# A change to a kernel

A Trainium2 kernel in raw Bass. Each change is traced through the code before it is run; then its result is given, and at the end why.

## The inputs

From the reference program:

~~~python
kernel_name = 'mk_flamingo_gated_d2_seqx_r8_421dc9'
~~~

The reference program's inputs, by name, type and shape:

~~~text
x: float32 [4, 256, 256]
ctx_1024: float32 [4, 256, 128]
mask_BxS2_bf1: bool [4, 256]
g_xattn: float32 [2]
g_ffn: float32 [2]
L0_xattn_in_proj_w: float32 [256, 128]
L0_xattn_conv_w: float32 [256, 1, 4]
L0_xattn_conv_b: float32 [256]
L0_xattn_x_proj_w: float32 [40, 256]
L0_xattn_dt_proj_w: float32 [256, 8]
L0_xattn_dt_proj_b: float32 [256]
L0_xattn_A_log: float32 [256, 16]
L0_xattn_D: float32 [256]
L0_ffn_gate_w: float32 [64, 256]
L0_ffn_wg: float32 [64, 256, 96]
L0_ffn_wu: float32 [64, 256, 96]
L0_ffn_wd: float32 [64, 96, 256]
L1_xattn_Wq: float32 [256, 2048]
L1_xattn_Wk: float32 [128, 1024]
L1_xattn_Wv: float32 [128, 1024]
L1_xattn_Wo: float32 [2048, 256]
L1_ffn_w1: float32 [1024, 256]
L1_ffn_b1: float32 [1024]
L1_ffn_ln_g: float32 [1024]
L1_ffn_ln_b: float32 [1024]
L1_ffn_w2: float32 [256, 1024]
L1_ffn_b2: float32 [256]
~~~

## The kernel

This version passes the check below. Parts that the changes do not touch are left out, as marked.

~~~python
from contextlib import ExitStack
import concourse.bass as bass
from concourse import mybir
ALU = mybir.AluOpType
ACT = mybir.ActivationFunctionType
AX = mybir.AxisListType
F32 = mybir.dt.float32
F32R = mybir.dt.float32r
BF16 = mybir.dt.bfloat16
I32 = mybir.dt.int32
U32 = mybir.dt.uint32
U8 = mybir.dt.uint8
P = 128
class Chain:
    def __init__(self, engine, sem):
        self.engine, self.sem, self.base, self.n = engine, sem, 0, 0
    def step(self, ins):
        self.n += 1
        ins.then_inc(self.sem, 1)
    def wait(self, back=0):
        self.engine.wait_ge(self.sem, self.base + self.n - back)
    def link(self, ins):
        self.step(ins)
        self.wait()
B, L, H, DM = 4, 256, 256, 128
NT = B * L // P
NS, NCONV, DTR = 16, 4, 8
DT = H // P
E, K, CAP, I = 64, 8, 64, 96
SLOTS = E * CAP
NH, NKV, DH = 16, 8, 128
FI = 1024
FT = FI // P
EPS = 1e-5
MAGIC = 12582912.0
# ... lines 36 to 41 left out
def build_program(nc, t, out):
    with ExitStack() as ctx:
        mamba_scope = ExitStack()
        def sb(name, shape, dt=F32, scope=ctx):
            return scope.enter_context(nc.sbuf_tensor(name, shape, dt))
        def sem(name):
            return ctx.enter_context(nc.semaphore(name))
# ... lines 49 to 55 left out
        before = sb("before", [P, P], BF16)
        mhalf = sb("mhalf", [P, 8])
        x = sb("x", [P, NT, H])
        xn = sb("xn", [P, NT, H])
        ctxT = sb("ctxT", [P, B, PAD + L])
        ctx_tm = sb("ctx_tm", [P, NT, DM])
        gates = sb("gates", [P, 4])
        tg = sb("tg", [P, 4])
        stats = sb("stats", [P, NT, 6])
        mv = sb("mv", [P, NT, 2])
        ve = sb("ve", [P, NT])
        rstd = sb("rstd", [P, NT])
        idx_s = sb("idx_s", [P, NT * K], I32)
        idx_g = sb("idx_g", [P, NT * K], I32)
        wv = sb("wv", [P, NT * K])
        mbias = sb("mbias", [P, B, L], BF16)
        alive = sb("alive", [P, B])
        wgu = sb("wgu", [P, RING, 2, GROUP, 2 * I])
# ... lines 74 to 84 left out
        u = msb("u", [P, DT, B * L])
        dtv = msb("dtv", [P, DT, B * L])
        du = msb("du", [P, DT, B * L])
        sz = msb("sz", [P, NT, L])
        nmr = msb("nmr", [P, NT])
        split = msb("split", [P, B * L], BF16)
# ... lines 91 to 106 left out
        chosen = msb("chosen", [P, NT, E], BF16)
# ... lines 108 to 115 left out
        mk8 = msb("mk8", [P, B, L], U8)
# ... lines 117 to 124 left out
        rest = msb("rest", [P, B * L])
        dtlow = msb("dtlow", [P, B * L])
        sp = [msb(f"sp{k}", [P, B * L]) for k in range(4)]
# ... lines 128 to 130 left out
        w1T = sb("w1T", [P, 2, FI], BF16)
        w2T = sb("w2T", [P, FT, H], BF16)
        wmean = sb("wmean", [P, 2])
# ... lines 134 to 156 left out
        G = sb("G", [P, 2, K, H])
        xb = ebuf[:, 0:2 * H].rearrange("p (a h) -> p a h", a=2)
# ... lines 159 to 170 left out
        pr = sb("pr", [P, 2, 2, L])
        psum_ = sb("psum_", [P, 2, 2])
        pinv = sb("pinv", [P, 2, 2])
        pn = sb("pn", [P, 2, 2, L])
# ... lines 175 to 177 left out
        flat_b = wdn[:].rearrange("p a b c -> p (a b c)")
        hbuf = flat_a[:, 0:2 * FI].rearrange("p (a n) -> p a n", a=2)
        lng, lnb, b1v = (flat_a[:, k * FI:(k + 1) * FI] for k in (2, 3, 4))
        b2v = flat_b[:, 0:H]
        xq = flat_b[:, H:2 * H].bitcast(BF16)
        xqT = flat_b[:, 2 * H:3 * H].bitcast(BF16)
# ... lines 184 to 189 stand in the diff
        frm = sb("frm", [P, 2, 2])
        famax = sb("famax", [P, 2, 2])
# ... lines 192 to 197 stand in the diff
        d_scat = [sem("d_scat0"), sem("d_scat1")]
        consts_ready, zeros_ready = sem("consts_ready"), sem("zeros_ready")
        wink_ready = sem("wink_ready")
        ctxT_in_psum, winT_in_psum, smallT_in_psum = sem("ctxT_in_psum"), sem("winT_in_psum"), sem("smallT_in_psum")
        ctxT_ready, winT_ready, smallT_ready = sem("ctxT_ready"), sem("winT_ready"), sem("smallT_ready")
        conv_done, u_ready = sem("conv_done"), sem("u_ready")
# ... lines 204 to 208 left out
        ve_ready, rstd_ready = sem("ve_ready"), sem("rstd_ready")
        nmr_ready, tg_ready = sem("nmr_ready"), sem("tg_ready")
# ... lines 211 to 232 left out
        xn3_ready, xnT3_in_psum, xnT3_hi, xnT3_ready = (sem("xn3_ready"), sem("xnT3_in_psum"), sem("xnT3_hi"),
# ... lines 234 to 236 left out
        q_done, q_hi, q_ready = sem("q_done"), sem("q_hi"), sem("q_ready")
        s_done, s_masked, p_exp, p_inv, p_ready = (sem("s_done"), sem("s_masked"), sem("p_exp"), sem("p_inv"),
                                                   sem("p_ready"))
        pT_in_psum, pT_hi, pT_ready = sem("pT_in_psum"), sem("pT_hi"), sem("pT_ready")
        av_done, o_hi, o_ready, o_added = sem("av_done"), sem("o_hi"), sem("o_ready"), sem("o_added")
        x3_ready = sem("x3_ready")
# ... lines 243 to 252 stand in the diff
        def wait_count(engine, s, n):
            if not isinstance(n, int) or n > 0:
                engine.wait_ge(s, n)
        def bank(k):
            return ps[:, k, :]
        def cols(ap, a, b):
            return ap[:, a:b]
        @block.sync
        def _(sp_):
# ... lines 262 to 275 left out
            dma(x[:], t["x"].rearrange("b (c p) h -> p (b c) h", p=P)).then_inc(d_x, 16)
# ... lines 277 to 282 left out
            def weights(group, slot, wait):
                if wait is not None:
                    sp_.wait_ge(down_done, wait)
                es = slice(group * GROUP, group * GROUP + GROUP) if isinstance(group, int) else \
                    bass.ds(group * GROUP, GROUP)
                for k, name in enumerate(("L0_ffn_wg", "L0_ffn_wu")):
# ... lines 289 to 303 left out
            def rows(p, j, wait):
                if wait is not None:
                    sp_.wait_ge(xeT_in_psum, wait)
                at = slice(P * p, P * p + P) if isinstance(p, int) else bass.ds(P * p, P)
# ... lines 308 to 325 left out
            for dst, name in ((b1v, "L1_ffn_b1"), (lng, "L1_ffn_ln_g"), (lnb, "L1_ffn_ln_b"), (b2v, "L1_ffn_b2")):
                dma(dst, t[name].partition_broadcast(P)).then_inc(d_vec, 16)
            out_rows = out.rearrange("b (c p) h -> b p c h", p=P)
            with sp_.Fori(0, B) as b:
                sp_.wait_ge(f_out, b + 1)
                dma(out_rows[bass.ds(b, 1)].rearrange("a p c h -> (a p) c h"), yb).then_inc(d_out, 16)
            sp_.wait_ge(d_out, 16 * B)
# ... lines 333 to 336 left out
        def _(pool):
# ... lines 338 to 343 left out
            chain.wait()
            chain.link(nc.gpsimd.affine_select(out=ident[:], in_=ident[:], compare_op=ALU.not_equal, fill=1.0, base=0,
# ... lines 346 to 349 left out
            nc.gpsimd.memset(mhalf[:], -0.5).then_inc(consts_ready, 1)
            for part in (0, 64, 96):
                chain.link(nc.gpsimd.affine_select(out=picks[:], in_=picks[:], compare_op=ALU.not_equal, fill=1.0,
# ... lines 353 to 359 left out
            pool.wait_ge(ve_ready, 1)
            nc.gpsimd.tensor_tensor(rstd[:], ve[:], mhalf[:], ALU.pow).then_inc(rstd_ready, 1)
# ... lines 362 to 367 left out
            def scatter(hb, c, k):
                nc.gpsimd.indirect_dma_start(
                    xin, bass.IndirectOffsetOnAxis(ap=idx_s[:, c * K + k:c * K + k + 1], axis=0),
                    xn[:, c, :], None, bounds_check=SLOTS - 1, oob_is_err=False).then_inc(d_scat[hb], 16)
            def root(hb):
                pool.wait_ge(ve_ready, 2 + hb)
                nc.gpsimd.tensor_tensor(rstd[:, 4 * hb:4 * hb + 4], ve[:, 4 * hb:4 * hb + 4], mhalf[:, 0:4],
                                        ALU.pow).then_inc(rstd_ready, 1)
            pool.wait_ge(dt_ready, 1)
            pool.wait_ge(u_ready, 4)
            chain.link(nc.gpsimd.tensor_tensor(du[:, 0], dtv[:, 0], u[:, 0], ALU.mult))
# ... lines 379 to 395 left out
            for c in range(4, NT):
# ... lines 397 to 399 left out
            def put(p, j):
                pool.wait_ge(eo_ready, p + 1)
                at = slice(P * p, P * p + P) if isinstance(p, int) else bass.ds(P * p, P)
# ... lines 403 to 409 left out
            def gather(b, cc, k):
                if cc == 0 and k == 0:
                    pool.wait_ge(idx_here, b + 1)
                    nc.gpsimd.tensor_tensor(spare_pool[:], mhalf[:, 0:2], mhalf[:, 0:2], ALU.mult)
                nc.gpsimd.indirect_dma_start(
                    G[:, cc, k, :], None, eout,
                    bass.IndirectOffsetOnAxis(ap=idx_b[:, cc * K + k:cc * K + k + 1], axis=0),
                    bounds_check=SLOTS, oob_is_err=False).then_inc(d_gath[cc][2 * k // K], 16)
            def root3(b):
                pool.wait_ge(ve3_ready, b + 1)
                nc.gpsimd.tensor_tensor(rstd3[:], ve3[:], mhalf[:, 0:2], ALU.pow)\
                    .then_inc(rstd3_ready, 1)
            def normalise(b, h):
                i = NH * b + h
                pool.wait_ge(p_inv, i + 1)
                wait_count(pool, pT_in_psum, i - 1)
# ... lines 426 to 437 stand in the diff
                if last:
                    normalise(b, NH - 1)
            for cc in range(2):
                for k in range(K):
                    gather(0, cc, k)
            root3(0)
            attend(0, True, False)
# ... lines 445 to 456 stand in the diff
            roots(B - 1, 1)
        @block.scalar
        def _(act):
            chain = Chain(act, act_steps)
            A = nc.scalar.activation
            act.wait_ge(zeros_ready, 2)
            for k in range(2):
                act.wait_ge(ctxT_in_psum, k + 1)
                A(ctxT[:, 2 * k:2 * k + 2, PAD:], bank(k).rearrange("p (b l) -> p b l", b=2), ACT.Copy)\
                    .then_inc(ctxT_ready, 1)
            for d in range(DT):
                act.wait_ge(winT_in_psum, d + 1)
                A(winT[:, d], bank(2 + d).rearrange("p (k e) -> p k e", k=NCONV), ACT.Copy).then_inc(winT_ready, 1)
            act.wait_ge(d_small, 144)
            for d in range(DT):
                for hb in range(2):
                    act.wait_ge(conv_done, 2 * d + hb + 1)
                    A(u[:, d, 512 * hb:512 * hb + 512], bank(2 * d + hb), ACT.Silu,
                      bias=convb[:, d:d + 1]).then_inc(u_ready, 1)
            act.wait_ge(nmr_ready, 1)
            act.wait_ge(rstd_ready, 1)
            for c in range(NT):
                last = A(sz[:, c, :], x[:, c, :], ACT.Silu, scale=rstd[:, c:c + 1], bias=nmr[:, c:c + 1])
            act.wait_ge(xdbl_done, 2)
            xdbl = ps[:, 4:6, :].rearrange("p a b -> p (a b)")
            for rows in (slice(64, 128), slice(0, 32)):
                A(split[rows, :], xdbl[rows, :], ACT.Copy).then_inc(split_high, 1)
            A(tg[:], gates[:], ACT.Tanh).then_inc(tg_ready, 1)
            A(amat[:], alog[:], ACT.Exp).then_inc(a_exp, 1)
            for d in range(DT):
                act.wait_ge(dtraw_done, 2 * d + 2)
                chain.link(A(sp[2 * d][:], ps[:, 2 * d:2 * d + 2, :].rearrange("p a b -> p (a b)"), ACT.Abs,
                             bias=dtb[:, d:d + 1]))
                A(sp[2 * d + 1][:], sp[2 * d][:], ACT.Exp, scale=-1.0).then_inc(sp_exp, 1)
            for d in range(DT):
                act.wait_ge(sp_u, d + 1)
                A(dtv[:, d], sp[2 * d][:], ACT.Ln).then_inc(sp_ln, 1)
                A((rest, dtlow)[d][:], ps[:, 2 * d:2 * d + 2, :].rearrange("p a b -> p (a b)"), ACT.Relu,
                  bias=dtb[:, d:d + 1]).then_inc(sp_relu, 1)
# ... lines 496 to 498 left out
            def decay(hb, m, j):
                i, d = 32 * hb + 4 * m + j, j % 2
                wait_count(act, scanned, i - 1)
                A(bank(d).rearrange("p (b l) -> p b l", b=2)[:, :, 1:],
                  dtv[:, d, 512 * hb:512 * hb + 512].rearrange("p (b l) -> p b l", b=2)[:, :, 1:],
                  ACT.Exp, scale=amat[:, d, bass.ds(2 * m + j // 2, 1)]).then_inc(da_ready, 1)
            def copy_b(hb, m, k):
# ... lines 506 to 510 left out
                A(brow[:, k, :], bank(4 + k), ACT.Copy).then_inc(b_copied, 1)
# ... lines 512 to 516 left out
            for hb in range(2):
# ... lines 518 to 524 left out
                for k in range(2):
                    A(xnT[:, 2 * k:2 * k + 2].rearrange("p a b c -> p (a b c)"), bank(6 + k), ACT.Copy)\
                        .then_inc(xnT_ready, 1)
                act.wait_ge(lsub_ready, hb + 1)
                A(pexp[:], lsub[:], ACT.Exp).then_inc(pexp_ready, 1)
            for k in range(4):
                act.wait_ge(kvT_in_psum, k + 1)
                dst = (wkT, wvT)[k // 2]
                A(dst[:, 4 * (k % 2):4 * (k % 2) + 4, :].rearrange("p a b -> p (a b)"), bank(k), ACT.Copy)\
                    .then_inc(kvT_ready, 1)
            for g in range(NKV):
# ... lines 536 to 538 left out
                A(wqT[:, g % 2].rearrange("p a b -> p (a b)"), bank(4 + g % 2), ACT.Copy).then_inc(wqT_ready, 1)
                for k, dst in enumerate((mqk, nvo)):
                    act.wait_ge(mn_done, 2 * g + k + 1)
                    A(dst[0][:, 2 * g:2 * g + 2].rearrange("p a b c -> p (a b c)" if k == 0 else "p a b -> p (a b)"),
                      bank(6 - 4 * (g % 2) + k), ACT.Copy).then_inc(mn_hi, 1)
            def turn(p, j):
# ... lines 545 to 547 left out
                A(xeT[:, j % 2].rearrange("p a b -> p (a b)"), bank(j % 2)[:, 0:2 * P], ACT.Copy).then_inc(xeT_ready, 1)
            def gate(p, j):
# ... lines 550 to 552 left out
                A(sg[:, j % 2, :], ps[:, 2 + j % 2, 0:I], ACT.Silu).then_inc(sg_ready, 1)
            def turned_rows(p, j):
# ... lines 555 to 557 left out
                A(hT[:, j % 2, :], ps[0:I, 6 + j % 2, 0:P], ACT.Copy).then_inc(hT_ready, 1)
# ... lines 559 to 575 left out
            for k in range(4):
                act.wait_ge(wternT_in_psum, k + 1)
                dst = w1T[:, k, :] if k < 2 else w2T[:, 4 * k - 8:4 * k - 4, :].rearrange("p a b -> p (a b)")
                A(dst, bank(4 + k).bitcast(BF16), ACT.Copy).then_inc(wternT_ready, 1)
            def context_high(b):
                wait_count(act, s_done, NH * b)
                A(cT[0][:], ctxT[:, bass.ds(b, 1), PAD:].rearrange("p a l -> p (a l)"), ACT.Copy).then_inc(c_hi, 1)
            def context_rows_high(b):
                wait_count(act, av_done, NH * b)
                A(cS[0][:], ctx_tm[:, bass.ds(2 * b, 2), :], ACT.Copy).then_inc(c_hi, 1)
            def norm_high(b):
                act.wait_ge(xnT3_in_psum, b + 1)
                A(xnT3[0][:].rearrange("p a b -> p (a b)"), bank(0), ACT.Copy).then_inc(xnT3_hi, 1)
            def keep_x2(b):
                act.wait_ge(combined, 2 * b + 2)
                A(x[:, bass.ds(2 * b, 2), :], xb, ACT.Copy).then_inc(x2_kept, 1)
            def q_high(b, h):
# ... lines 593 to 595 left out
                A(qT[0][:, h % 2], bank(0)[:, 0:L], ACT.Copy).then_inc(q_hi, 1)
            def exps(b, h):
# ... lines 598 to 600 left out
                for tt in range(2):
                    last = A(pr[:, h % 2, tt, :], sneg[:, h % 2, tt, :], ACT.Exp, scale=-1.0,
                             bias=smin[:, h % 2, tt:tt + 1], accum_out=psum_[:, h % 2, tt:tt + 1])
                last.then_inc(p_exp, 1)
            def pT_high(b, h):
# ... lines 606 to 608 left out
                A(pT[0][:, h % 2].rearrange("p a b -> p (a b)"), bank(3 + h % 2), ACT.Copy).then_inc(pT_hi, 1)
            def o_high(b, h):
# ... lines 611 to 613 left out
                A(oT[0][:, h % 2], bank(5)[:, 0:L], ACT.Copy).then_inc(o_hi, 1)
# ... lines 615 to 639 left out
            with act.Fori(1, B - 1) as b:
                attend(b, False, False)
            attend(B - 1, False, True)
            def gelu_silu(b):
                act.wait_ge(f_h, b + 1)
                for k in range(2):
# ... lines 646 to 659 stand in the diff
            turned(0)
            gelu_silu(0)
            with act.Fori(0, B - 1) as b:
                turned(b + 1)
                squares(b)
                gelu_silu(b + 1)
            squares(B - 1)
        @block.tensor
        def _(pe):
# ... lines 669 to 712 left out
            def spread(hb, row, to, s):
                pick = sel[:, bass.ds(row, 1), :].rearrange("p a m -> p (a m)")
# ... lines 715 to 732 left out
            for hb in range(2):
# ... lines 734 to 757 left out
                for c in range(4):
                    pe.wait_ge(xn_ready, 4 * hb + c + 1)
                    for d in range(2):
                        last = pe.transpose(ps[:, 6 + c // 2, H * (c % 2) + P * d:H * (c % 2) + P * d + P],
                                            xn[:, 4 * hb + c, P * d:P * d + P], ident[:])
# ... lines 763 to 780 left out
            for k in range(4):
                src = (wk, wvv)[k // 2]
                for j in range(4):
                    at = P * (4 * (k % 2) + j)
                    last = pe.transpose(ps[:, k, P * j:P * j + P], src[:, at:at + P], ident[:])
# ... lines 786 to 870 left out
            for k in range(4):
                if k % 2 == 0:
                    pe.wait_ge(wtern_ready, k // 2 + 1)
                for j in range(8):
                    if k < 2:
                        src, at = wtern[:, H * j + P * k:H * j + P * k + P], P * j
                    else:
                        src = wtern[:, FI * (j % 2) + P * (4 * (k - 2) + j // 2):][:, 0:P]
                        at = H * (j // 2) + P * (j % 2)
                    last = pe.transpose(bank(4 + k).bitcast(BF16)[:, at:at + P], src, identb[:])
# ... lines 881 to 885 left out
            def turn_xn3(b):
# ... lines 887 to 891 left out
                for j in range(2):
                    for cc in range(2):
                        last = pe.transpose(ps[:, 0, L * j + P * cc:L * j + P * cc + P],
                                            xn[:, cc, P * j:P * j + P], ident[:])
                last.then_inc(xnT3_in_psum, 1)
# ... lines 897 to 915 left out
            def turn_p(b, h):
# ... lines 917 to 919 left out
                for st in range(2):
                    for tt in range(2):
                        last = pe.transpose(ps[:, 3 + h % 2, L * st + P * tt:L * st + P * tt + P],
                                            pn[:, h % 2, tt, P * st:P * st + P], ident[:])
# ... lines 924 to 961 left out
            with pe.Fori(1, B - 1) as b:
                attend(b, False, False)
            attend(B - 1, False, True)
            def into(b):
                pe.wait_ge(f_q, b + 1)
                for k in range(2):
                    for j in range(2):
                        last = pe.transpose(bank(0).bitcast(BF16)[:, H * k + P * j:H * k + P * j + P],
                                            xq[:, H * k + P * j:H * k + P * j + P], identb[:])
# ... lines 971 to 978 left out
            def out_of(b):
                for k in range(2):
                    pe.wait_ge(f_hq, 2 * b + k + 1)
                    for j in range(FT):
                        at = FI * k + P * j
                        last = pe.transpose(bank(5 + k).bitcast(BF16)[:, P * j:P * j + P], hq[:, at:at + P], identb[:])
                    last.then_inc(f_hqT_in_psum, 1)
                for k in range(2):
                    pe.wait_ge(f_hqT, 2 * b + k + 1)
                    for j in range(FT):
                        at = FI * k + P * j
# ... lines 990 to 992 left out
            pe.wait_ge(x3_ready, B)
            into(0)
            with pe.Fori(0, B - 1) as b:
                into(b + 1)
                out_of(b)
            out_of(B - 1)
        @block.vector
        def _(dve):
# ... lines 1001 to 1003 left out
            V.memset(ctxT[:, :, 0:PAD], 0.0).then_inc(zeros_ready, 1)
            chain.step(V.memset(xpT[:], 0.0))
            chain.step(V.memset(split[32:64, :], 0.0))
            dve.wait_ge(d_win, 32)
            for d in range(DT):
# ... lines 1009 to 1014 stand in the diff
            small = ps[:, 4, 0:DT * n_x].rearrange("p (d r) -> p d r", d=DT)
            for at in (0, 64, 96):
                V.tensor_copy(xpT[:, :, at:at + 2 * NS], small[:, :, DTR:])
            V.tensor_copy(xpT[:, :, 32:32 + DTR], small[:, :, 0:DTR])
# ... lines 1019 to 1034 stand in the diff
            V.tensor_scalar(mbias[:], mbias[:], -1.0, -MASKED, ALU.add, ALU.mult).then_inc(mask_ready, 1)
            dve.wait_ge(xdbl_done, 2)
            xdbl = ps[:, 4:6, :].rearrange("p a b -> p (a b)")
            V.tensor_copy(dtlow[32:32 + DTR, :], xdbl[32:32 + DTR, :]).then_inc(dtlow_ready, 1)
            dve.wait_ge(split_high, 2)
            chain.link(V.tensor_tensor(rest[64:128, :], xdbl[64:128, :], split[64:128, :], ALU.subtract))
            chain.link(V.tensor_copy(split[64:128, :], rest[64:128, :]))
            chain.link(V.tensor_tensor(rest[96:128, :], rest[96:128, :], split[96:128, :], ALU.subtract))
# ... lines 1043 to 1045 left out
            for d in range(DT):
                dve.wait_ge(sp_exp, d + 1)
                V.tensor_scalar(sp[2 * d][:], sp[2 * d + 1][:], 1.0, None, ALU.add).then_inc(sp_u, 1)
            for d in range(DT):
                dve.wait_ge(sp_u, d + 1)
                chain.link(V.scalar_tensor_tensor(sp[2 * d + 1][:], sp[2 * d][:], -1.0, sp[2 * d + 1][:],
                                                  ALU.add, ALU.subtract))
                dve.wait_ge(sp_ln, d + 1)
                chain.link(V.tensor_tensor(dtv[:, d], dtv[:, d], sp[2 * d + 1][:], ALU.subtract))
                dve.wait_ge(sp_relu, d + 1)
                V.tensor_tensor(dtv[:, d], dtv[:, d], (rest, dtlow)[d][:], ALU.add).then_inc(dt_ready, 1)
# ... lines 1057 to 1065 left out
            def scan(hb, m, j):
# ... lines 1067 to 1075 left out
                V.tensor_tensor_scan(hst[:, j, :], bank(j % 2), dbu[:, j, :], 0.0, ALU.mult, ALU.add)\
# ... lines 1077 to 1094 left out
            for hb in range(2):
# ... lines 1096 to 1104 left out
                for d in range(DT):
                    chain.step(V.scalar_tensor_tensor(yz[:, d, :], u[:, d, 512 * hb:512 * hb + 512],
                                                      dskip[:, d:d + 1], bank(2 + d), ALU.mult, ALU.add))
                chain.wait()
# ... lines 1109 to 1116 left out
                for b in range(2):
                    part = half[:, 512 * b:512 * b + 512]
                    chain.step(V.scalar_tensor_tensor(part, bank(4 + b), tg[:, 0:1], part, ALU.mult, ALU.add))
                chain.wait()
                for c in range(4 * hb, 4 * hb + 4):
                    last = V.bn_stats(stats[:, c, :], x[:, c, :])
                    chain.step(last)
                chain.wait()
                for c in range(4 * hb, 4 * hb + 4):
                    chain.step(V.bn_aggr(mv[:, c, :], stats[:, c, :]))
                chain.wait()
                V.tensor_scalar(ve[:, 4 * hb:4 * hb + 4], mv[:, 4 * hb:4 * hb + 4, 1], EPS, None, ALU.add)\
                    .then_inc(ve_ready, 1)
                V.tensor_copy(wsum[:, 0:1], tg[:, 0:1]).then_inc(x1_ready, 1)
                dve.wait_ge(rstd_ready, 2 + hb)
                for c in range(4 * hb, 4 * hb + 4):
                    V.tensor_scalar(xn[:, c, :], x[:, c, :], mv[:, c, 0:1], rstd[:, c:c + 1],
                                    ALU.subtract, ALU.mult).then_inc(xn_ready, 1)
                dve.wait_ge(logits_ready, hb + 1)
                logits = ps[:, 4, 0:4 * E].rearrange("p (c e) -> p c e", c=4)
                chain.link(V.tensor_reduce(nmax[:], logits, AX.X, ALU.max))
                V.tensor_tensor(lsub[:], logits, nmax[:].unsqueeze(2).to_broadcast([P, 4, E]), ALU.subtract)\
# ... lines 1139 to 1142 left out
                chain.wait()
# ... lines 1144 to 1146 left out
                chain.wait()
# ... lines 1148 to 1150 left out
                chain.step(V.tensor_reduce(wsum[:], top8[:], AX.X, ALU.add))
                chain.wait()
                chain.link(V.reciprocal(wsum[:], wsum[:]))
# ... lines 1154 to 1158 left out
                chain.step(V.tensor_tensor(slotv[:], pos, iota_slot[:].unsqueeze(1).to_broadcast([P, 4, E]), ALU.add))
                chain.wait()
                chain.link(V.tensor_tensor(slotv[:], slotv[:], over[:], ALU.add))
                for c in range(6):
# ... lines 1163 to 1165 left out
                    if 1 <= c < 5:
                        chain.wait(back=1 if c < 4 else 0)
                        chain.step(V.tensor_reduce(slotk[:, c - 1, :], hot[:, c - 1], AX.X, ALU.add))
                    if c > 1:
                        chain.wait(back=2 if c < 4 else 1 if c < 5 else 0)
# ... lines 1171 to 1175 left out
                chain.wait()
                chain.step(V.tensor_tensor(keep[:], keep[:], top8[:], ALU.mult))
                V.tensor_copy(idx_g[:, span], slotg[:].rearrange("p c k -> p (c k)"))
                chain.wait()
                V.tensor_tensor(wv[:, span].rearrange("p (c k) -> p c k", c=4), keep[:],
                                wsum[:].unsqueeze(2).to_broadcast([P, 4, K]), ALU.mult).then_inc(idx_ready, 1)
            for g in range(NKV):
                for k, dst in enumerate((mqk, nvo)):
                    dve.wait_ge(mn_hi, 2 * g + k + 1)
                    shape = "p a b c -> p (a b c)" if k == 0 else "p a b -> p (a b)"
                    V.tensor_tensor(dst[1][:, 2 * g:2 * g + 2].rearrange(shape), bank(6 - 4 * (g % 2) + k),
                                    dst[0][:, 2 * g:2 * g + 2].rearrange(shape).bitcast(F32), ALU.subtract)\
# ... lines 1188 to 1211 left out
            def hold():
                V.memset(spare[:, 0:1], 0.0)
            def add_choice(b, cc, k):
                c = 2 * b + cc
                w = wv[:, bass.ds(c * K + k, 1)]
                if k % (K // 2) == 0:
                    dve.wait_ge(d_gath[cc][2 * k // K], 8 * K * (b + 1))
                if k == 0:
                    last = V.tensor_scalar(G[:, cc, 0, :], G[:, cc, 0, :], w, None, ALU.mult)
                else:
                    dve.wait_ge(comb_steps, 8 * c + k)
                    last = V.scalar_tensor_tensor(G[:, cc, 0, :], G[:, cc, k, :], w, G[:, cc, 0, :],
                                                  ALU.mult, ALU.add)
                last.then_inc(comb_steps, 1)
            def add_experts(b, cc):
                c = 2 * b + cc
                xc = x[:, bass.ds(c, 1), :].rearrange("p a h -> p (a h)")
# ... lines 1229 to 1231 left out
                V.scalar_tensor_tensor(xb[:, cc, :], G[:, cc, 0, :], tg[:, 2:3], xc, ALU.mult, ALU.add)\
                    .then_inc(combined, 1)
                dve.wait_ge(combined, c + 1)
                V.bn_stats(stats[:, cc, :], xb[:, cc, :]).then_inc(ln_steps, 1)
                dve.wait_ge(ln_steps, 2 * c + 1)
                hold()
                V.bn_aggr(mv[:, cc, :], stats[:, cc, :]).then_inc(ln_steps, 1)
                if cc == 1:
                    dve.wait_ge(ln_steps, 4 * b + 4)
                    V.tensor_scalar(ve3[:], mv[:, 0:2, 1], EPS, None, ALU.add)\
                        .then_inc(ve3_ready, 1)
            def next_indices(b):
                V.tensor_copy(idx_b[:], idx_g[:, bass.ds(2 * b * K, 2 * K)]).then_inc(idx_here, 1)
            def norm3(b):
# ... lines 1246 to 1248 left out
                else:
                    dve.wait_ge(xnT3_in_psum, b)
                for cc in range(2):
                    last = V.tensor_scalar(xn[:, cc, :], xb[:, cc, :], mv[:, cc, 0:1], rstd3[:, cc:cc + 1],
                                           ALU.subtract, ALU.mult)
                last.then_inc(xn3_ready, 1)
            def low(dst, src, hi, s):
                V.tensor_tensor(dst, src, hi.bitcast(F32), ALU.subtract).then_inc(s, 1)
            def batch_mask(b):
                wait_count(dve, s_masked, NH * b)
                V.tensor_copy(mb[:], mbias[:, bass.ds(b, 1), :].rearrange("p a l -> p (a l)")).then_inc(mb_ready, 1)
            def context_low(b):
                dve.wait_ge(c_hi, 2 * b + 1)
                low(cT[1][:], ctxT[:, bass.ds(b, 1), PAD:].rearrange("p a l -> p (a l)"), cT[0][:], c_ready)
            def context_rows_low(b):
                dve.wait_ge(c_hi, 2 * b + 2)
                low(cS[1][:].rearrange("p a b -> p (a b)"),
                    ctx_tm[:, bass.ds(2 * b, 2), :].rearrange("p a b -> p (a b)"),
# ... lines 1267 to 1276 left out
            def masked(b, h):
# ... lines 1278 to 1282 left out
                hold()
                for tt in range(2):
                    last = V.tensor_tensor_reduce(sneg[:, h % 2, tt, :], ps[:, 1 + h % 2, L * tt:L * tt + L], mb[:],
                                                  -(DH ** -0.5), 3e38, ALU.add, ALU.min,
                                                  accum_out=smin[:, h % 2, tt:tt + 1])
                last.then_inc(s_masked, 1)
            def inverse(b, h):
# ... lines 1290 to 1292 left out
                V.reciprocal(pinv[:, h % 2, :], psum_[:, h % 2, :]).then_inc(inv_steps, 1)
                dve.wait_ge(inv_steps, i + 1)
                V.tensor_scalar(pinv[:, h % 2, :], pinv[:, h % 2, :], alive[:, bass.ds(b + h // NH, 1)], None,
# ... lines 1296 to 1305 left out
                wait_count(dve, o_added, i - 1)
                low(oT[1][:, h % 2], bank(5)[:, 0:L], oT[0][:, h % 2], o_ready)
            def add_attention(b):
                dve.wait_ge(o_added, NH * b + NH)
                dve.wait_ge(x2_kept, b + 1)
                for tt in range(2):
# ... lines 1312 to 1317 stand in the diff
                for h in range(NH + 3 if last else NH):
                    if h == NH - 2 and not last:
                        norm_low(b + 1)
                    if h == 3 and not first:
                        context_rows_low(b)
                    if h == 4 and not first:
# ... lines 1324 to 1335 left out
                    if not (last and h + 2 >= NH):
                        q_low(b, h + 2)
                    if 5 <= h < 13 and not last:
                        for k in range(2):
                            add_choice(b + 1, (h - 5) // 4, 2 * ((h - 5) % 4) + k)
                    if h in (9, 12) and not last:
# ... lines 1342 to 1347 stand in the diff
            dve.wait_ge(mask_ready, 1)
            batch_mask(0)
            dve.wait_ge(d_ffn, 32)
            chain.step(V.tensor_reduce(wabs[:, 0:1], w1.rearrange("p a h -> p (a h)"), AX.X, ALU.add,
                                       apply_absolute_value=True))
            V.tensor_reduce(wabs[:, 1:2], w2.rearrange("p a b -> p (a b)"), AX.X, ALU.add,
                            apply_absolute_value=True).then_inc(wabs_ready, 1)
            dve.wait_ge(wsum_done, 1)
            chain.link(V.tensor_scalar(wmean[:], ps[:, 3, 0:2], 1.0 / (H * FI), 1e-5, ALU.mult, ALU.max))
            chain.link(V.reciprocal(wscale[:], wmean[:]))
            for k, flat in enumerate((w1.rearrange("p a h -> p (a h)"), w2.rearrange("p a b -> p (a b)"))):
                chain.link(V.tensor_scalar(flat, flat, wscale[:, k:k + 1], MAGIC, ALU.mult, ALU.add))
                chain.link(V.tensor_scalar(flat, flat, MAGIC, 1.0, ALU.subtract, ALU.min))
                if k:
                    dve.wait_ge(wternT_in_psum, 2)
                V.tensor_scalar(wtern, flat, -1.0, None, ALU.max).then_inc(wtern_ready, 1)
# ... lines 1364 to 1369 left out
            context_rows_low(0)
            norm_low(0)
            q_low(0, 0)
            q_low(0, 1)
            attend(0, True, False)
            with dve.Fori(1, B - 1) as b:
# ... lines 1376 to 1436 stand in the diff
                for k in range(2):
                    for j in range(2):
                        last = V.scalar_tensor_tensor(hbuf[:, k, 512 * j:512 * j + 512], bank(1 + 2 * k + j),
                                                      fback[:, 0, k:k + 1], b1v[:, 512 * j:512 * j + 512],
# ... lines 1441 to 1468 stand in the diff
                scales(step, sync, 1)
                for k in range(2):
                    last = V.tensor_scalar(hbuf[:, k, :], hbuf[:, k, :], fqs[:, 1, k:k + 1], MAGIC, ALU.mult, ALU.add)
                step(last)
                sync()
                for k in range(2):
                    step(V.tensor_scalar(hbuf[:, k, :], hbuf[:, k, :], MAGIC, 127.0, ALU.subtract, ALU.min))
                    sync()
                    V.tensor_scalar(hq[:, FI * k:FI * k + FI], hbuf[:, k, :], -128.0, None, ALU.max)                        .then_inc(f_hq, 1)
            def finish(b):
                dve.wait_ge(f_y, b + 1)
                wait_count(dve, d_out, 16 * b)
                for k in range(2):
                    last = V.scalar_tensor_tensor(yb[:, k, :], ps[:, 7, H * k:H * k + H], fback[:, 1, k:k + 1], b2v,
                                                  ALU.mult, ALU.add)
                last.then_inc(f_end, 1)
# ... lines 1485 to 1501 stand in the diff
    import numpy as np
    import concourse.bacc as bacc
    from concourse.bass_utils import run_bass_kernel_spmd
    nc = bacc.Bacc("TRN2", target_bir_lowering=False, num_devices=1)
    arrays, tensors = {}, {}
# ... lines 1507 to 1513 left out
    out = nc.dram_tensor("out_0", (B, L, H), F32, kind="ExternalOutput").ap()
# ... lines 1515 to 1517 left out
~~~

## The check

Each version is built for the chip and then run in the instruction-level simulator with its race detector on. The run must end, and the outputs must be finite and agree with the reference within bounds. A version can fail by a data race, a semaphore race, a deadlock, NaN or inf, wrong values, a read of memory that it has not written, or a refusal by the build. The simulator fills memory that was never written with NaN and refuses most reads of bytes that still belong to an earlier tile.

## Change 1, to the kernel above

~~~diff
--- before.py
+++ after.py
@@ -184,6 +184,9 @@
         hq = flat_b[:, 3 * H:7 * H].bitcast(BF16)
         hqT = flat_b[:, 7 * H:11 * H].bitcast(BF16)
         yb = flat_b[:, 11 * H:13 * H].rearrange("p (a n) -> p a n", a=2)
+        hmid = [G[:, k, 0:FI // H, :].rearrange("p a h -> p (a h)") for k in range(2)]
+        scratch = [G[:, k, FI // H:2 * FI // H, :].rearrange("p a h -> p (a h)") for k in range(2)] + \
+            [v[:].rearrange("p a b l -> p (a b l)") for v in (pr, pn)]
         fve = sb("fve", [P, 2, 2])
         frt = sb("frt", [P, 2, 2])
         fms = sb("fms", [P, 2, 2])
@@ -192,6 +195,9 @@
         fqs = sb("fqs", [P, 2, 2])
         fback = sb("fback", [P, 2, 2])
         fsq = sb("fsq", [P, 2])
+        fsum = sb("fsum", [P, 2])
+        fmean = sb("fmean", [P, 2])
+        fdev = sb("fdev", [P, 2])
         d_ctx, d_mask, d_win, d_small, d_x = sem("d_ctx"), sem("d_mask"), sem("d_win"), sem("d_small"), sem("d_x")
         d_zero, d_kv, d_qo, d_ffn = sem("d_zero"), sem("d_kv"), sem("d_qo"), sem("d_ffn")
         d_w = [sem(f"d_w{k}") for k in range(RING)]
@@ -243,10 +249,12 @@
         f_var = [sem("f_var0"), sem("f_var1")]
         f_root = [sem("f_root0"), sem("f_root1")]
         f_q, f_qT_in_psum, f_qT, f_h_done = sem("f_q"), sem("f_qT_in_psum"), sem("f_qT"), sem("f_h_done")
-        f_h, f_silu, f_act, f_hn, f_sq = sem("f_h"), sem("f_silu"), sem("f_act"), sem("f_hn"), sem("f_sq")
+        f_h, f_silu, f_hn = sem("f_h"), sem("f_silu"), sem("f_hn")
+        f_act = sem("f_act")
         f_hq, f_hqT_in_psum, f_hqT, f_y, f_out = (sem("f_hq"), sem("f_hqT_in_psum"), sem("f_hqT"), sem("f_y"),
                                                   sem("f_out"))
         mb_ready = sem("mb_ready")
+        f_mean = sem("f_mean")
         f_front, f_back, f_end = sem("f_front"), sem("f_back"), sem("f_end")
         comb_steps, ln_steps, inv_steps = sem("comb_steps"), sem("ln_steps"), sem("inv_steps")
         block = ctx.enter_context(nc.Block())
@@ -426,12 +434,22 @@
                 nc.gpsimd.tensor_tensor(pn[:, h % 2], pr[:, h % 2],
                                         pinv[:, h % 2, :].unsqueeze(2).to_broadcast([P, 2, L]), ALU.mult)\
                     .then_inc(p_ready, 1)
+            def root_of(b, which, k):
+                src, dst = ((fve, frt), (fms, frm))[k]
+                pool.wait_ge(f_var[which], 2 * b + k + 1)
+                nc.gpsimd.tensor_tensor(dst[:, which, :], src[:, which, :], mhalf[:, 0:2], ALU.pow)\
+                    .then_inc(f_root[which], 1)
+            def roots(b, which):
+                for k in range(2):
+                    root_of(b, which, k)
             def attend(b, first, last):
                 for h in range(NH):
                     if not last and h == 13:
                         root3(b + 1)
                     if not (first and h == 0):
                         normalise(b, h - 1)
+                    if last and h in (6, 8):
+                        root_of(0, 0, (h - 6) // 2)
                     if not last and h < K:
                         for k in range(2):
                             gather(b + 1, h // 4, 2 * (h % 4) + k)
@@ -445,12 +463,6 @@
             with pool.Fori(1, B - 1) as b:
                 attend(b, False, False)
             attend(B - 1, False, True)
-            def roots(b, which):
-                for k, (src, dst) in enumerate(((fve, frt), (fms, frm))):
-                    pool.wait_ge(f_var[which], 2 * b + k + 1)
-                    nc.gpsimd.tensor_tensor(dst[:, which, :], src[:, which, :], mhalf[:, 0:2], ALU.pow)\
-                        .then_inc(f_root[which], 1)
-            roots(0, 0)
             with pool.Fori(0, B - 1) as b:
                 roots(b + 1, 0)
                 roots(b, 1)
@@ -646,14 +658,19 @@
                     A(hbuf[:, k, :], hbuf[:, k, :], ACT.Silu).then_inc(f_silu, 1)
                 for k in range(2):
                     act.wait_ge(f_silu, 2 * b + k + 1)
-                    A(hbuf[:, k, :], hbuf[:, k, :], ACT.Gelu).then_inc(f_act, 1)
+                    A(hbuf[:, k, :], hbuf[:, k, :], ACT.Gelu, accum_out=fsum[:, k:k + 1]).then_inc(f_act, 1)
+                act.wait_ge(f_mean, b + 1)
+                for k in range(2):
+                    last = A(scratch[k], hbuf[:, k, :], ACT.Square,
+                             bias=fmean[:, k:k + 1], accum_out=fdev[:, k:k + 1])
+                last.then_inc(f_act, 1)
             def turned(b):
                 act.wait_ge(f_qT_in_psum, b + 1)
                 A(xqT, bank(0).bitcast(BF16)[:, 0:2 * H], ACT.Copy).then_inc(f_qT, 1)
             def squares(b):
                 for k in range(2):
                     act.wait_ge(f_hn, 2 * b + k + 1)
-                    A(G[:, k, 0:FI // H, :].rearrange("p a h -> p (a h)"), hbuf[:, k, :], ACT.Square, accum_out=fsq[:, k:k + 1]).then_inc(f_sq, 1)
+                    A(scratch[2 + k], hbuf[:, k, :], ACT.Square, accum_out=fsq[:, k:k + 1]).then_inc(f_act, 1)
                 for k in range(2):
                     act.wait_ge(f_hqT_in_psum, 2 * b + k + 1)
                     A(hqT[:, FI * k:FI * k + FI], bank(5 + k).bitcast(BF16), ACT.Copy).then_inc(f_hqT, 1)
@@ -1009,6 +1026,16 @@
                 for k in range(NCONV):
                     last = V.tensor_scalar(wink[:, d, k, :], win[:, d, :], convw[:, d, k:k + 1], None, ALU.mult)
                 last.then_inc(wink_ready, 1)
+            dve.wait_ge(d_x, 16)
+            for c in range(NT):
+                chain.step(V.bn_stats(stats[:, c, :], x[:, c, :]))
+            chain.wait()
+            for c in range(NT):
+                chain.step(V.bn_aggr(mv[:, c, :], stats[:, c, :]))
+            chain.wait()
+            V.tensor_scalar(ve[:], mv[:, :, 1], EPS, None, ALU.add).then_inc(ve_ready, 1)
+            dve.wait_ge(rstd_ready, 1)
+            V.scalar_tensor_tensor(nmr[:], mv[:, :, 0], -1.0, rstd[:], ALU.mult, ALU.mult).then_inc(nmr_ready, 1)
             chain.wait()
             dve.wait_ge(smallT_in_psum, 1)
             n_x = DTR + 2 * NS
@@ -1019,16 +1046,6 @@
             V.tensor_copy(dtwT[32:32 + DTR, :], ps[0:DTR, 5, 0:H])
             V.tensor_copy(gwT[:], ps[:, 6, 0:2 * E].rearrange("p (d e) -> p d e", d=2)).then_inc(smallT_ready, 1)
             dve.wait_ge(d_small, 144)
-            dve.wait_ge(d_x, 16)
-            for c in range(NT):
-                chain.step(V.bn_stats(stats[:, c, :], x[:, c, :]))
-            chain.wait()
-            for c in range(NT):
-                chain.step(V.bn_aggr(mv[:, c, :], stats[:, c, :]))
-            chain.wait()
-            V.tensor_scalar(ve[:], mv[:, :, 1], EPS, None, ALU.add).then_inc(ve_ready, 1)
-            dve.wait_ge(rstd_ready, 1)
-            V.scalar_tensor_tensor(nmr[:], mv[:, :, 0], -1.0, rstd[:], ALU.mult, ALU.mult).then_inc(nmr_ready, 1)
             dve.wait_ge(d_mask, 16)
             chain.link(V.tensor_copy(mbias[:], mk8[:]))
             chain.link(V.tensor_reduce(alive[:], mbias[:], AX.X, ALU.max))
@@ -1312,6 +1329,70 @@
                     xc = x[:, bass.ds(2 * b + tt, 1), :].rearrange("p a h -> p (a h)")
                     last = V.scalar_tensor_tensor(xc, ps[:, 6 + tt, 0:H], tg[:, 1:2], xc, ALU.mult, ALU.add)
                 last.then_inc(x3_ready, 1)
+            def steps_of(s, per, b, done=0):
+                n = [done]
+                def step(ins):
+                    n[0] += 1
+                    assert n[0] <= per
+                    ins.then_inc(s, 1)
+                def sync():
+                    dve.wait_ge(s, per * b + n[0])
+                return step, sync
+            def scales(step, sync, w):
+                step(V.tensor_tensor(famax[:, w, :], famax[:, w, :], frm[:, w, :], ALU.mult))
+                sync()
+                step(V.tensor_scalar(famax[:, w, :], famax[:, w, :], 1e-5, None, ALU.max))
+                sync()
+                step(V.reciprocal(fqs[:, w, :], famax[:, w, :]))
+                step(V.tensor_scalar(fback[:, w, :], famax[:, w, :], wmean[:, w:w + 1], None, ALU.mult))
+                sync()
+                step(V.scalar_tensor_tensor(fqs[:, w, :], fqs[:, w, :], 127.0, frm[:, w, :], ALU.mult, ALU.mult))
+                sync()
+            def front_stats(b):
+                step, sync = steps_of(f_front, 17, b)
+                step(V.tensor_copy(xb, x[:, bass.ds(2 * b, 2), :]))
+                sync()
+                for k in range(2):
+                    step(V.bn_stats(stats[:, k, :], xb[:, k, :]))
+                sync()
+                hold()
+                for k in range(2):
+                    step(V.bn_aggr(mv[:, k, :], stats[:, k, :]))
+                sync()
+                V.tensor_scalar(fve[:, 0, :], mv[:, 0:2, 1], EPS, None, ALU.add).then_inc(f_var[0], 1)
+            def front_norm(b):
+                step, sync = steps_of(f_front, 17, b, 5)
+                dve.wait_ge(f_root[0], 2 * b + 1)
+                for k in range(2):
+                    step(V.tensor_scalar(xn[:, k, :], xb[:, k, :], mv[:, k, 0:1], frt[:, 0, k:k + 1],
+                                         ALU.subtract, ALU.mult))
+                step(V.tensor_tensor(fms[:, 0, :], mv[:, 0:2, 1], frt[:, 0, :], ALU.mult))
+                sync()
+                step(V.tensor_tensor(fms[:, 0, :], fms[:, 0, :], frt[:, 0, :], ALU.mult))
+                sync()
+                V.tensor_scalar(fms[:, 0, :], fms[:, 0, :], EPS, None, ALU.add).then_inc(f_var[0], 1)
+                step(V.tensor_reduce(famax[:, 0, :], xn[:, 0:2, :], AX.X, ALU.max, apply_absolute_value=True))
+            def front_scales(b):
+                step, sync = steps_of(f_front, 17, b, 10)
+                sync()
+                dve.wait_ge(f_root[0], 2 * b + 2)
+                scales(step, sync, 0)
+            def front_round(b):
+                step, sync = steps_of(f_front, 17, b, 15)
+                for k in range(2):
+                    last = V.tensor_scalar(xn[:, k, :], xn[:, k, :], fqs[:, 0, k:k + 1], MAGIC, ALU.mult, ALU.add)
+                step(last)
+                sync()
+                flat = xn[:, 0:2, :].rearrange("p a h -> p (a h)")
+                step(V.tensor_scalar(flat, flat, MAGIC, 127.0, ALU.subtract, ALU.min))
+                sync()
+                V.tensor_scalar(xq, flat, -128.0, None, ALU.max).then_inc(f_q, 1)
+            def middle(b):
+                dve.wait_ge(f_act, 5 * b + 2)
+                V.tensor_scalar(fmean[:], fsum[:], -1.0 / FI, None, ALU.mult).then_inc(f_mean, 1)
+            def spread_of(b):
+                dve.wait_ge(f_act, 5 * b + 3)
+                V.tensor_scalar(fve[:, 1, :], fdev[:], 1.0 / FI, EPS, ALU.mult, ALU.add).then_inc(f_var[1], 1)
             def attend(b, first, last):
                 if not last:
                     next_indices(b + 1)
@@ -1342,6 +1423,16 @@
                         add_experts(b + 1, h // 12)
                     if h == 13 and not last:
                         norm3(b + 1)
+                    if last and h == 5:
+                        chain.link(V.tensor_scalar(wmean[:], wmean[:], 1.0 / 127.0, None, ALU.mult))
+                        dve.wait_ge(xnT3_in_psum, B)
+                        front_stats(0)
+                    if last and h == 7:
+                        front_norm(0)
+                    if last and h == 9:
+                        front_scales(0)
+                    if last and h == 11:
+                        front_round(0)
                 if last:
                     add_attention(b)
             next_indices(0)
@@ -1376,61 +1467,7 @@
                 attend(b, False, False)
             attend(B - 1, False, True)
             dve.wait_ge(x3_ready, B)
-            dve.wait_ge(xnT3_in_psum, B)
             dve.wait_ge(d_vec, 64)
-            chain.link(V.tensor_scalar(wmean[:], wmean[:], 1.0 / 127.0, None, ALU.mult))
-            def steps_of(s, per, b):
-                n = [0]
-                def step(ins):
-                    n[0] += 1
-                    assert n[0] <= per
-                    ins.then_inc(s, 1)
-                def sync():
-                    dve.wait_ge(s, per * b + n[0])
-                return step, sync
-            def scales(step, sync, w):
-                step(V.tensor_tensor(famax[:, w, :], famax[:, w, :], frm[:, w, :], ALU.mult))
-                sync()
-                step(V.tensor_scalar(famax[:, w, :], famax[:, w, :], 1e-5, None, ALU.max))
-                sync()
-                step(V.reciprocal(fqs[:, w, :], famax[:, w, :]))
-                step(V.tensor_scalar(fback[:, w, :], famax[:, w, :], wmean[:, w:w + 1], None, ALU.mult))
-                sync()
-                step(V.scalar_tensor_tensor(fqs[:, w, :], fqs[:, w, :], 127.0, frm[:, w, :], ALU.mult, ALU.mult))
-                sync()
-            def front(b):
-                step, sync = steps_of(f_front, 17, b)
-                step(V.tensor_copy(xb, x[:, bass.ds(2 * b, 2), :]))
-                sync()
-                for k in range(2):
-                    step(V.bn_stats(stats[:, k, :], xb[:, k, :]))
-                sync()
-                hold()
-                for k in range(2):
-                    step(V.bn_aggr(mv[:, k, :], stats[:, k, :]))
-                sync()
-                V.tensor_scalar(fve[:, 0, :], mv[:, 0:2, 1], EPS, None, ALU.add).then_inc(f_var[0], 1)
-                dve.wait_ge(f_root[0], 2 * b + 1)
-                for k in range(2):
-                    step(V.tensor_scalar(xn[:, k, :], xb[:, k, :], mv[:, k, 0:1], frt[:, 0, k:k + 1],
-                                         ALU.subtract, ALU.mult))
-                step(V.tensor_tensor(fms[:, 0, :], mv[:, 0:2, 1], frt[:, 0, :], ALU.mult))
-                sync()
-                step(V.tensor_tensor(fms[:, 0, :], fms[:, 0, :], frt[:, 0, :], ALU.mult))
-                sync()
-                V.tensor_scalar(fms[:, 0, :], fms[:, 0, :], EPS, None, ALU.add).then_inc(f_var[0], 1)
-                step(V.tensor_reduce(famax[:, 0, :], xn[:, 0:2, :], AX.X, ALU.max, apply_absolute_value=True))
-                sync()
-                dve.wait_ge(f_root[0], 2 * b + 2)
-                scales(step, sync, 0)
-                for k in range(2):
-                    last = V.tensor_scalar(xn[:, k, :], xn[:, k, :], fqs[:, 0, k:k + 1], MAGIC, ALU.mult, ALU.add)
-                step(last)
-                sync()
-                flat = xn[:, 0:2, :].rearrange("p a h -> p (a h)")
-                step(V.tensor_scalar(flat, flat, MAGIC, 127.0, ALU.subtract, ALU.min))
-                sync()
-                V.tensor_scalar(xq, flat, -128.0, None, ALU.max).then_inc(f_q, 1)
             def hidden(b):
                 dve.wait_ge(f_h_done, b + 1)
                 wait_count(dve, f_hq, 2 * b)
@@ -1441,28 +1478,20 @@
                                                       ALU.mult, ALU.add)
                 last.then_inc(f_h, 1)
             def back(b):
-                step, sync = steps_of(f_back, 17, b)
-                for k in range(2):
-                    dve.wait_ge(f_act, 2 * b + k + 1)
-                    for j in range(2):
-                        step(V.bn_stats(stats[:, 2 + 2 * k + j, :], hbuf[:, k, 512 * j:512 * j + 512]))
-                sync()
-                hold()
-                for k in range(2):
-                    step(V.bn_aggr(mv[:, 2 + k, :], stats[:, 2 + 2 * k:4 + 2 * k, :].rearrange("p a b -> p (a b)")))
-                sync()
-                V.tensor_scalar(fve[:, 1, :], mv[:, 2:4, 1], EPS, None, ALU.add).then_inc(f_var[1], 1)
-                for k in range(2):
-                    step(V.scalar_tensor_tensor(hbuf[:, k, :], hbuf[:, k, :], mv[:, 2 + k, 0:1], lng,
-                                                ALU.subtract, ALU.mult))
+                step, sync = steps_of(f_back, 11, b)
+                dve.wait_ge(f_mean, b + 1)
+                for k in range(2):
+                    step(V.scalar_tensor_tensor(hmid[k], hbuf[:, k, :], fmean[:, k:k + 1], lng,
+                                                ALU.add, ALU.mult))
+                spread_of(b)
                 dve.wait_ge(f_root[1], 2 * b + 1)
                 sync()
                 for k in range(2):
-                    V.scalar_tensor_tensor(hbuf[:, k, :], hbuf[:, k, :], frt[:, 1, k:k + 1], lnb,
+                    V.scalar_tensor_tensor(hbuf[:, k, :], hmid[k], frt[:, 1, k:k + 1], lnb,
                                            ALU.mult, ALU.add).then_inc(f_hn, 1)
                 dve.wait_ge(f_hn, 2 * b + 2)
                 step(V.tensor_reduce(famax[:, 1, :], hbuf[:], AX.X, ALU.max, apply_absolute_value=True))
-                dve.wait_ge(f_sq, 2 * b + 2)
+                dve.wait_ge(f_act, 5 * b + 5)
                 V.tensor_scalar(fms[:, 1, :], fsq[:], 1.0 / FI, EPS, ALU.mult, ALU.add).then_inc(f_var[1], 1)
                 dve.wait_ge(f_root[1], 2 * b + 2)
                 sync()
@@ -1485,17 +1514,21 @@
                 dve.wait_ge(f_end, b + 1)
                 V.scalar_tensor_tensor(yb, yb, tg[:, 3:4], x[:, bass.ds(2 * b, 2), :], ALU.mult, ALU.add)                    .then_inc(f_out, 1)
             def turn(b, first):
-                front(b + 1)
+                front_stats(b + 1)
                 if not first:
                     finish(b - 1)
+                front_norm(b + 1)
+                front_scales(b + 1)
+                middle(b)
+                front_round(b + 1)
                 back(b)
                 hidden(b + 1)
-            front(0)
             hidden(0)
             turn(0, True)
             with dve.Fori(1, B - 1) as b:
                 turn(b, False)
             finish(B - 2)
+            middle(B - 1)
             back(B - 1)
             finish(B - 1)
 def kernel(**inputs):
~~~

### Trace

1. The hunks, in order.
 - `hmid` = G[:, k, 0:4] and `scratch` = G[:, k, 4:8] plus `pr` and `pn` flattened. All are views.
 - New tiles `fsum`, `fmean`, `fdev`, each [P, 2].
 - Semaphores: `f_sq` goes and `f_mean` arrives. `f_act` remains.
 - Pool: `root_of` is split out. `roots(0, 0)` becomes two calls in the last attend, at h = 6 and h = 8.
 - Scalar: Gelu gains `accum_out` fsum. Two centred Squares are added. `squares` writes pr/pn and counts on `f_act`.
 - Vector start: the x statistics move ahead of the `smallT_in_psum` wait.
 - Vector: `front` is cut into four parts, and `middle` and `spread_of` are added. The first front runs in the last attend at h = 5, 7, 9, 11.
 - Vector `back`: bn_stats is dropped, `hmid` is used, and the step count is 11. `turn` and the tail are reordered.

2. Views and operands. G is [P, 2, 8, 256], so 0:4 and 4:8 are disjoint 1024-element runs per k. `pr` and `pn` are [P, 2, 2, 256], which also flatten to 1024. All four match `hbuf[:, k, :]`. `pr`, `pn` and `G` are made above the new lines. The Square's bias is a [P, 1] fp32 column, a form the Trainium skill on ScalarE allows (per-partition pointer operand). The new tiles hold 24 bytes per partition before padding; the total cannot be formed.

3. Are the step counts right?
 - Front: `front_stats` steps 1 + 2 + 2 = 5. `front_norm` starts at 5 and steps 2 + 1 + 1 + 1, reaching 10. `front_scales` starts at 10, first waits for 17b+10, and its five steps reach 15. `front_round` reaches 17.
 - Back: 2 hmid, 1 reduce, 5 scales, 1 round, 2 clamps, which is 11.
 - Both agree with `per`, and a symbolic b scales by the same number.

4. `f_act` by hand.
 - b=0: the Gelus give 1 and 2. The act queue then waits for `f_mean` ≥ 1. The second Square gives 3, and `squares(0)` gives 4 and 5.
 - b=1: Gelus 6, 7; Square 8; squares 9, 10. For b=3 the counts end at 20.
 - The vector waits are 5b+2, 5b+3 and 5b+5. Can another increment meet 5b+3 early? All increments come from one engine, whose queue is strict FIFO by the Trainium skill's PSUM page. The act queue stops at 5b+2 for `f_mean` and at 5b+3 for `f_hn`. Each count has a single meaning.

5. Can `f_mean` deadlock?
 - First trip: the vector queue runs `hidden(0)`, `front_stats(1)`, `front_norm(1)`, `front_scales(1)`, `middle(0)`. The front parts need only Pool's `roots(1, 0)`, which is first in Pool's loop. `middle(0)` needs the Gelus, released by `f_h`. `f_mean` = 1 follows.
 - Middle trip b=1: `finish(0)` precedes `middle(1)` and needs `f_y` = 1, hence `squares(0)`'s `f_hqT`. The act loop runs `turned(1)`, `squares(0)`, then `gelu_silu(1)`, so that work stands ahead of the block on `f_mean`.
 - Last: `finish(2)`, `middle(3)`, `back(3)`. `squares(2)` precedes `gelu_silu(3)`. No cycle.
 - `turned(b+1)` follows `gelu_silu(b)` and needs `f_q` from `front_round(b+1)`, which comes after `middle(b)`. That closes too.

6. The data of the normalisation.
 - fmean = -sum/1024, Square(h + fmean) sums into fdev, fdev/1024 + EPS is the population variance, and hmid = (h + fmean)·lng. The algebra matches the removed form.
 - Does the vector rewrite `hbuf` while the act queue still squares it? `spread_of` waits for 5b+3 and `f_root[1]` follows before the `lnb` instruction. The act Square reads `hbuf` only after `f_mean`, hence after both Gelus completed.
 - `hmid` is read after `sync()` at its two steps.
 - `fsum` and `fdev` are rewritten only after `f_h` b+2, which `hidden(b+1)` raises after `middle(b)` and `back(b)`. `fmean` is rewritten after 5(b+1)+2, past the older Squares.

7. `pr` and `pn` as scratch. Could Pool still read `pr`, or the tensor queue still read `pn`? `squares(0)` waits for `f_hn`, raised after the vector's `x3_ready` ≥ B, which follows `o_added` for all 16 heads of the last batch. That needs p_ready and the transposes of every head. G's gathers were consumed by `add_choice` in earlier batches. Closed.

8. The early front in the last attend.
 - Does `front_stats(0)` read x of batch 0 too soon, now that the `x3_ready` wait comes later? The preceding `chain.link` on `wmean` waits for a vector instruction issued after `add_attention(0)`; by the Trainium skill's FIFO statement that older write has finished.
 - `xb` has another reader, `keep_x2(3)` on scalar. Formerly `add_attention` had waited for `x2_kept` = 4 first. At h = 5 the printed vector code shows no such wait. `keep_x2(3)` becomes ready when `combined` reaches 8, at h = 12 of batch 2. Its place in scalar's attend is left out. The vector's q_low at h = 5 works on head 7 of batch 3, after scalar's `q_high` there. If `keep_x2(3)` sits in batch 2's trip, its completion is implied. The exact line is unseen.
 - `xn` is rewritten at h = 7, after the `xnT3_in_psum` ≥ B wait. That increment is needed for batch 3's q already, so it cannot block.
 - `xq` lies in `wdn`, whose expert use ended before attention; b2v's bytes 0:H are disjoint. The tensor queue still waits for `x3_ready` before `into(0)`.

9. Pool against vector in the last attend.
 - Pool's h = 6: `normalise(3, 5)`, then a wait for `f_var[0]` ≥ 1, raised at vector h = 5. Vector h = 7 waits for `f_root[0]` ≥ 1. Does `normalise(3, 5)` need vector work past h = 7? It needs `p_inv` of head 5 and the transposes through head 3. The last loop runs to NH + 3, so stages lag by at most three heads, and the inverse stage is early among them.
 - Pool's h = 8 similarly needs vector h = 7, and vector h = 9 needs `normalise` through head 7. The margin is the same. The exact lags are in omitted lines.
 - Counts: `f_root[0]` = 2 afterwards, then the loop's `roots(1, 0)` waits for 3 and 4. This agrees with 2b+k+1.

10. Other overwrites across trips. `front_round(b+1)` overwrites `xq` after `hidden(b)` saw `f_h_done`, which follows the transposes of `xq`. `fback[:, 0]` is rewritten after `hidden(b)` in vector order and behind the `sync()` waits of `front_stats(b+1)`, which are met by vector instructions issued after `hidden(b)`. `finish(b-1)` reads `fback[:, 1]` before `back(b)`. `stats` 2..5 and `mv` 2, 3 have no users now.

11. The moved x statistics. They need `d_x`, then Pool's `rstd` after `ve_ready`. `wink_ready` is already raised ahead of them. `mhalf` precedes Pool's wait. Nothing printed in Pool before that wait needs `smallT_ready`. `chain.wait()` still covers the `xpT` memset before its copies.

12. Forecast: a pass. No fault is found in the printed lines. The riskiest new access is the early `xb` write at h = 5 against `keep_x2(3)`, closed through the vector's waits on scalar's batch 3 work. Next is the vector/Pool interleave.

Verdict before the run: it passes the check (chance of passing: 80 in 100).

### Result

The version passed the check.

## Why change 1 passed

A near version failed with a data race:

~~~text
RaceCondition: Single-core race (core 0)
WRITE(wgu) without proper synchronization with prior op READ(wgu) which is Activation instruction #600, but this WRITE is only synchronized with Activation instructions through #599.
Prior Instruction I-2176 : ACT Activation wait:S[f_mean]>=1 out=[dt.float32@G_set+1024:[[4096, 128], [1, 1024]], dt.float32@fdev_set:[[2, 128], [1, 1]]] in=[dt.float32@wgu_set:[[6144, 128], [1, 1024]], dt.float32@fmean_set:[[2, 128], [1, 1]], 1, 0] func=ActivationFunctionType.Square 
[cut]
~~~

From that version to this one:

~~~diff
--- before.py
+++ after.py
@@ -185,4 +185,7 @@
         hqT = flat_b[:, 7 * H:11 * H].bitcast(BF16)
         yb = flat_b[:, 11 * H:13 * H].rearrange("p (a n) -> p a n", a=2)
+        hmid = [G[:, k, 0:FI // H, :].rearrange("p a h -> p (a h)") for k in range(2)]
+        scratch = [G[:, k, FI // H:2 * FI // H, :].rearrange("p a h -> p (a h)") for k in range(2)] + \
+            [v[:].rearrange("p a b l -> p (a b l)") for v in (pr, pn)]
         fve = sb("fve", [P, 2, 2])
         frt = sb("frt", [P, 2, 2])
@@ -659,5 +662,5 @@
                 act.wait_ge(f_mean, b + 1)
                 for k in range(2):
-                    last = A(G[:, k, FI // H:2 * FI // H, :].rearrange("p a h -> p (a h)"), hbuf[:, k, :], ACT.Square,
+                    last = A(scratch[k], hbuf[:, k, :], ACT.Square,
                              bias=fmean[:, k:k + 1], accum_out=fdev[:, k:k + 1])
                 last.then_inc(f_act, 1)
@@ -668,5 +671,5 @@
                 for k in range(2):
                     act.wait_ge(f_hn, 2 * b + k + 1)
-                    A(G[:, k, 0:FI // H, :].rearrange("p a h -> p (a h)"), hbuf[:, k, :], ACT.Square, accum_out=fsq[:, k:k + 1]).then_inc(f_act, 1)
+                    A(scratch[2 + k], hbuf[:, k, :], ACT.Square, accum_out=fsq[:, k:k + 1]).then_inc(f_act, 1)
                 for k in range(2):
                     act.wait_ge(f_hqT_in_psum, 2 * b + k + 1)
@@ -1477,6 +1480,7 @@
             def back(b):
                 step, sync = steps_of(f_back, 11, b)
-                for k in range(2):
-                    step(V.scalar_tensor_tensor(hbuf[:, k, :], hbuf[:, k, :], fmean[:, k:k + 1], lng,
+                dve.wait_ge(f_mean, b + 1)
+                for k in range(2):
+                    step(V.scalar_tensor_tensor(hmid[k], hbuf[:, k, :], fmean[:, k:k + 1], lng,
                                                 ALU.add, ALU.mult))
                 spread_of(b)
@@ -1484,5 +1488,5 @@
                 sync()
                 for k in range(2):
-                    V.scalar_tensor_tensor(hbuf[:, k, :], hbuf[:, k, :], frt[:, 1, k:k + 1], lnb,
+                    V.scalar_tensor_tensor(hbuf[:, k, :], hmid[k], frt[:, 1, k:k + 1], lnb,
                                            ALU.mult, ALU.add).then_inc(f_hn, 1)
                 dve.wait_ge(f_hn, 2 * b + 2)
~~~

The weak place is `hbuf`, now read by two engines at once. After `f_mean`, the activation queue runs `A(scratch[k], hbuf[:, k, :], ACT.Square, ...)` while the vector queue enters `back(b)`.

In the near version the vector's first instruction there wrote `hbuf[:, k, :]` in place. Its last activation wait before that write was `f_act` at 5b+2 in `middle`, which covers the two Gelus. The message agrees: the unordered prior READ(wgu) is Activation #600, printed as a Square waiting for `S[f_mean]>=1`, and the WRITE is synchronized only through #599, likely the second Gelu. The writer is not printed, but the printed code leaves only that in-place `ALU.add, ALU.mult` instruction: the `lnb` write stands after `spread_of(b)` and so after both Squares.

In this version that product goes to `hmid[k]`, so both engines only read `hbuf`. The next vector write to `hbuf`, with `lnb`, stands after `spread_of(b)`, whose `dve.wait_ge(f_act, 5 * b + 3)` is met only when the second Square completes. The added `f_mean` wait orders the vector's own read of `fmean`; it would not order the Square.

The deciding rule, from the message: a write must be synchronized with every earlier read of those bytes on another engine. Before the change, `bn_stats` on the vector engine took the statistics, so no Square read `hbuf` there.

The trace in hindsight. The forecast was right. Step 6 decided it: it asked whether the vector rewrites `hbuf` under the Squares and closed that with 5b+3 before the `lnb` write. Step 4 gave that count its single meaning. No step that the verdict rests on is proved false. Step 10's "have no users now" is too wide: the statistics at the vector's start and in the `hb` loop still use `stats[:, c, :]` and `mv[:, c, :]` for every c, so it holds only after the `hb` loop. Step 6 does not name the new `f_mean` wait ahead of the vector's read of `fmean`.

Steps 8 and 9 rested on left-out lines: the place of `keep_x2(3)` in scalar's attend, and the lag of the inverse stage ("at most three heads" is inferred from the loop bound `NH + 3` alone). The simulator pass shows that no race or deadlock was found there; it does not show those lines, and no chip run is shown.

To carry over. When a statistic moves to a second engine that reads a buffer, check that the first engine's next in-place write to that buffer waits for the completion count of that read, not only for the count of the instruction that produced the buffer.
